# A change to a kernel

A Trainium2 kernel in raw Bass. Each change is traced through the code before it is run; then its result is given, and at the end why.

## The inputs

From the reference program:

~~~python
kernel_name = 'mk_macaron_d2_jaxref_r8_3f34ee'
~~~

The reference program's inputs, by name, type and shape:

~~~text
L0_attn_X: float32 [8, 256, 128]
L0_attn_Wq: float32 [128, 1024]
L0_attn_Wk: float32 [128, 256]
L0_attn_Wv: float32 [128, 256]
L0_attn_Wo: float32 [1024, 128]
L0_ffn_Wg: float32 [128, 8]
L0_ffn_bg: float32 [8]
L0_ffn_W0: float32 [8, 128, 512]
L0_ffn_b0: float32 [8, 512]
L0_ffn_W1: float32 [8, 128, 512]
L0_ffn_b1: float32 [8, 512]
L0_ffn_W2: float32 [8, 512, 128]
L0_ffn_b2: float32 [8, 128]
L1_attn_w: float32 [128]
L1_attn_u: float32 [128]
L1_attn_rk: float32 [128]
L1_attn_rv: float32 [128]
L1_attn_rr: float32 [128]
L1_attn_crk: float32 [128]
L1_attn_crr: float32 [128]
L1_attn_Wk: float32 [128, 128]
L1_attn_Wv: float32 [128, 128]
L1_attn_Wr: float32 [128, 128]
L1_attn_Wck: float32 [512, 128]
L1_attn_Wcv: float32 [128, 512]
L1_attn_Wcr: float32 [128, 128]
L1_attn_ln1_g: float32 [128]
L1_attn_ln1_b: float32 [128]
L1_attn_ln2_g: float32 [128]
L1_attn_ln2_b: float32 [128]
L1_ffn_W1: float32 [8, 128, 512]
L1_ffn_b1: float32 [8, 512]
L1_ffn_W2: float32 [8, 512, 128]
L1_ffn_b2: float32 [8, 128]
L1_ffn_gate_W: float32 [128, 8]
L1_ffn_shared_W: float32 [128, 128]
L1_ffn_shared_b: float32 [128]
L1_ffn_gamma: float32 [128]
L1_ffn_beta: float32 [128]
~~~

## The kernel

This version passes the check below. Parts that the changes do not touch are left out, as marked.

~~~python
import concourse.bass as bass
from concourse import mybir
from contextlib import ExitStack
F32 = mybir.dt.float32
R32 = mybir.dt.float32r
U32 = mybir.dt.uint32
I32 = mybir.dt.int32
ALU = mybir.AluOpType
ACT = mybir.ActivationFunctionType
AX = mybir.AxisListType
P = 128
B, T, D = 8, 256, 128
NT = B * T // P
NBLK = 4
TPB = NT // NBLK
BC = TPB * P
E = 8
HC = 4
EPS = 1e-5
TS = P
NTILE = (2 * NT * P + E * (TS - 1)) // TS
NA = -(-NTILE // 2) * 2
SLOTS_BASE = 2 * NT * P
WSLOTS, XSLOTS, PIECES, LAG = 5, 6, 4, 3
BEHIND = 3
PLACES, PLAG, OUT, HIDS = 7, 7, 4, 12
# ... lines 27 to 45 left out
class Moe:
    def __init__(self, name, gated):
        self.name, self.gated = name, gated
        self.ups = 2 if gated else 1
        self.cols = GLU_COLS if gated else MLP_COLS
        self.places = WSLOTS if gated else PLACES
# ... lines 52 to 55 left out
        self.combine_scale = 0.5 if gated else 1.0
        self.func = ACT.Silu if gated else ACT.Gelu
def turns_of(slots, i):
    return len(range(i, NTILE, slots))
def signals_of_one_use(kind, what):
    if kind in ("glu", "mlp"):
        per = {"_up": HC * NTILE, "_act": HC * NTILE, "_hid": HC * NTILE, "_dn": HC * NTILE, "_gT": NTILE, "_xt": NTILE,
               "_ysb": NTILE, "_yT": NTILE, "_yo": NTILE, "_xn_out": 16 * NBLK, "_logits": 1, "_scattered": 16 * NTILE, "_incl": 1, "_offs": 1,
               "_te": 1, "_pos": 1, "_onehot": PIECES, "_table": 1, "_idx": 1, "_gap": 1, "_tanh": 1}
        places = WSLOTS if kind == "glu" else PLACES
        for i in range(places):
            per[f"_w_in{i}"] = 16 * turns_of(places, i)
        for i in range(XSLOTS):
# ... lines 69 to 78 stand in the diff
    def shared(self, what):
        return self.kind in ("glu", "mlp") and what not in OF_ONE_KIND
    def __add__(self, what):
        return ("moe" if self.shared(what) else self.kind) + what
    def at(self, what, value):
        return value + (self.moe_use if self.shared(what) else self.use) * signals_of_one_use(self.kind, what)
def later(value):
    return not isinstance(value, int) or value > 0
def build_program(nc, x_in, glu_pack, glu_gate, glu_gate_b, mlp_pack, mlp_gate, mlp_shared, mlp_rows,
                  attn_pack, rwkv_pack, rwkv_cols, out, stages=("glu", "attn", "glu", "mlp", "rwkv", "mlp")):
    ctx = ExitStack()
    with ctx:
        def sb(name, shape, dt=F32):
            return ctx.enter_context(nc.sbuf_tensor(name, shape, dt))
        sems = {}
        def sem(name):
            if name not in sems:
                sems[name] = ctx.enter_context(nc.semaphore(name))
            return sems[name]
        x_tok = sb("x_tok", [P, NT, D])
# ... lines 99 to 112 stand in the diff
        xn_tok = sb("xn_tok", [P, 2, TPB, D])
        xn_dram = nc.dram_tensor("xn_rows", [NT * P, D], F32)
        v_rows = nc.dram_tensor("v_rows", [2 * NBLK * 2 * XAW, 256], F32)
        y_dram = nc.dram_tensor("y_rows", [NTILE * TS, D], F32)
        banks = [ctx.enter_context(nc.psum_tensor(f"bank{i}", [P, 512], F32)) for i in range(8)]
# ... lines 118 to 137 left out
        shared_raw = sb("shared_raw", [P, D + 1])
        shared_row = sb("shared_row", [1, TPB * D])
        half_gamma = sb("half_gamma", [P, D])
        half_beta = sb("half_beta", [P, D])
# ... lines 142 to 163 left out
        w_tok = sb("w_tok", [P, 2, NT])
# ... lines 165 to 175 left out
        xm_tok, xT_sb, wt, eq_a, oh_a, oh_b, xg, xt, act_ring, hid, yt, yo, y_in, sh_tok, mix_w, cv_w = shared_place(
# ... lines 177 to 195 left out
        (xa, xb_f, xin, kf, vf, rf, mm, t1, t2, ss, aa, qf, zf, relu, kc, sig, outs) = shared_place(
            ("xa", [P, 2, 2, T + 1], F32), ("xb", [P, 2, 2, T + 1], F32), ("xin", [P, NT, D], F32),
            ("kf", [P, B, T], F32), ("vf", [P, B, T], F32), ("rf", [P, B, T], F32), ("mm", [P, B, T + 1], F32),
            ("t1", [P, B, T], F32), ("t2", [P, B, T], F32), ("ss", [P, B, T + 1], F32), ("aa", [P, B, T + 1], F32),
            ("qf", [P, B, T], F32), ("zf", [P, B, T], F32), ("relu", [P, 2, BC], F32), ("kc", [P, 4, BC], F32), ("sig", [P, 2, BC], F32),
            ("outs", [P, 2, BC], F32))
        order = [(Stage(kind, stages[:n].count(kind), sum(k in ("glu", "mlp") for k in stages[:n])), kind)
                 for n, kind in enumerate(stages)]
        def prepared(n):
            return n > 0 and order[n][1] == "rwkv" and order[n - 1][1] == "mlp"
        def feeds(n):
            return n + 1 < len(order) and prepared(n + 1)
        def x_done(n):
            return sem("x_loaded") if n < 0 else sem(order[n][0] + "_x_done")
# ... lines 210 to 212 left out
        def link(ins):
            chain[0] += 1
            ins.then_inc(sem("dve_chain"), 1)
            nc.vector.wait_ge(sem("dve_chain"), chain[0])
        block = ctx.enter_context(nc.Block())
        def rstd_pool(pool, st, name, n, slot=0):
            pool.wait_ge(sem(st + name + "_var"), st.at(name + "_var", n + 1))
            pool.tensor_tensor(rstd[:, slot, :], var_eps[:, slot, :], neghalf[:, :], ALU.pow).then_inc(
                sem(st + name + "_rstd"), 1)
# ... lines 222 to 225 left out
        def moments(v, st, name, src, slot=0):
            for t in range(TPB):
                ins = nc.vector.bn_stats(stats[:, slot, t, :], src(t))
            link(ins)
            for t in range(TPB):
                ins = nc.vector.bn_aggr(meanvar[:, slot, t, :], stats[:, slot, t, :])
            link(ins)
            nc.vector.tensor_scalar_add(var_eps[:, slot, :], meanvar[:, slot, :, 1], EPS).then_inc(
                sem(st + name + "_var"), 1)
        def normalise(v, st, name, src, n, slot=0, dst=None):
            v.wait_ge(sem(st + name + "_rstd"), st.at(name + "_rstd", n + 1))
            dst = dst or (lambda t: xn_tok[:, slot, t, :])
            for t in range(TPB):
                ins = nc.vector.tensor_scalar(dst(t), src(t), meanvar[:, slot, t, 0:1], rstd[:, slot, t:t + 1],
                                              ALU.subtract, ALU.mult)
            return ins
        def layernorm(v, st, name, src, n, dst=None):
# ... lines 243 to 248 left out
        def tile_weights(sp, n, st, m, j):
# ... lines 250 to 254 left out
            sp.dma_start(weight(m, j, 0, m.cols), pack[:, bass.ds(e * m.cols, m.cols)]).then_inc(
                sem(st + f"_w_in{slot}"), 16)
        def zero_values(sp):
            sp.wait_ge(sem("zero_rows_set"), 1)
            runs = 2 * NBLK * 2
            for first, count in ((0, LEFT), (LEFT + T, XAW - LEFT - T)):
                sp.dma_start(bass.AP(v_rows, first * 256, [[XAW * 256, runs], [256, count], [1, 256]]),
                             zero_rows[0:runs, :].unsqueeze(1).broadcast_to([runs, count, 256])).then_inc(
                    sem("v_zero"), 16)
        def moe_sp(sp, n, st, m):
# ... lines 265 to 278 left out
            sp.wait_ge(sem(st + "_scattered"), st.at("_scattered", 16 * NTILE))
# ... lines 280 to 284 left out
            for b in range(NBLK):
                src = y_dram.ap()[0:2 * NT * P, :].rearrange("(k p t) d -> p k t d", k=2, p=P)[:, :, TPB * b:TPB * (b + 1), :]
                for k in range(2):
                    sp.dma_start(y_in[:, k, TPB * b:TPB * (b + 1), :], src[:, k, :, :]).then_inc(
                        sem(st + f"_y_in{k}{b}"), 16)
        def xg_place(m, j):
            return j if not m.gated else j % XSLOTS
        def gather(pool, n, st, m, j):
            slot = j % XSLOTS
            if j >= XSLOTS and not m.gated:
# ... lines 295 to 301 left out
        def scatter(pool, n, st, m, j):
            pool.wait_ge(sem(st + "_yo"), st.at("_yo", j + 1))
            pool.indirect_dma_start(
                out=y_dram.ap()[0:2 * NT * P, :], out_offset=bass.IndirectOffsetOnAxis(ap=sidx[:, j:j + 1], axis=0),
                in_=yo[:, j, :], in_offset=None, bounds_check=SLOTS_BASE - 1, oob_is_err=False).then_inc(
                sem(st + "_scattered"), 16)
        def attn_weight(i):
            c, rest = divmod(i, 2)
            cols = slice(c * 512, (c + 1) * 512)
            nc.vector.wait_ge(sem("attn_in"), 16)
            if rest:
                nc.vector.wait_ge(sem("attn_w_ready"), i)
                ins = nc.vector.tensor_tensor(al[:, cols], attn_raw[:, cols], ah[:, cols].bitcast(F32), ALU.subtract)
# ... lines 315 to 317 left out
        def moe_pool(pool, n, st, m):
            for b in range(NBLK):
                pool.wait_ge(sem(st + "_in_var"), st.at("_in_var", b + 1))
                pool.tensor_tensor(scale_in[:, b, :], var_eps[:, b % 2, :], neghalf[:, :], ALU.pow).then_inc(
                    sem(st + "_in_rstd"), 1)
            pool.wait_ge(sem(st + "_xn_out"), st.at("_xn_out", 16 * NBLK))
            pool.wait_ge(sem(st + "_idx"), st.at("_idx", 1))
            if not m.gated:
                for j in range(NTILE):
# ... lines 327 to 334 stand in the diff
            for j in range(NTILE):
                if j + XSLOTS < NTILE:
                    gather(pool, n, st, m, j + XSLOTS)
                if j >= BEHIND:
# ... lines 339 to 344 stand in the diff
                act.activation(xT_sb[:, b, :], TRS[b % 2][:, :], ACT.Copy).then_inc(sem(st + "_xT_sb"), 1)
            def norm(b):
                act.wait_ge(sem(st + "_in_shift"), st.at("_in_shift", b + 1))
                for t in range(TPB):
                    ins = act.activation(xm_tok[:, TPB * b + t, :], x_tok[:, TPB * b + t, :], ACT.Identity,
                                         bias=shift_in[:, b, t:t + 1], scale=scale_in[:, b, t:t + 1])
# ... lines 351 to 357 left out
            act.activation(tanh_gap[:, :], gap[:, :], ACT.Tanh, scale=0.5).then_inc(sem(st + "_tanh"), 1)
            if not m.gated:
                for b in range(NBLK):
                    act.wait_ge(sem(st + "_shared"), st.at("_shared", b + 1))
                    act.activation(sh_tok[:, TPB * b:TPB * (b + 1), :],
# ... lines 363 to 368 stand in the diff
                if j >= 2:
                    act.wait_ge(sem(st + "_up"), st.at("_up", HC * (j - 1)))
                act.activation(xt[:, j % 2, :], XT, ACT.Copy).then_inc(sem(st + "_xt"), 1)
            def chunk(j, c):
                k = HC * j + c
# ... lines 374 to 376 left out
                act.activation(act_ring[:, k % 4, :], banks[k % 4][:, 0:TS], m.func,
                               bias=weight(m, j, m.bias_act + c, 1)).then_inc(sem(st + "_act"), 1)
            def tile_out(j):
# ... lines 380 to 382 left out
                act.activation(yt[:, j % 2, :], YD[j % 2], ACT.Identity,
                               bias=weight(m, j, m.bias_out, 1)).then_inc(sem(st + "_ysb"), 1)
# ... lines 385 to 395 left out
        def plain_tiles_act(act, n, st, m):
            def tile_in(j):
# ... lines 398 to 400 left out
                act.activation(xt[:, j % 4, :], turned_in(j), ACT.Copy).then_inc(sem(st + "_xt"), 1)
            def chunk(j, c):
# ... lines 403 to 406 left out
                act.activation(hid[:, k % HIDS, :], banks[j % 3][:, c * TS:(c + 1) * TS], m.func,
                               bias=weight(m, j, m.bias_act + c, 1)).then_inc(sem(st + "_hid"), 1)
            def tile_out(j):
# ... lines 410 to 412 left out
                act.activation(yt[:, j % 3, :], YD[j % 2], ACT.Identity,
                               bias=weight(m, j, m.bias_out, 1)).then_inc(sem(st + "_ysb"), 1)
# ... lines 415 to 424 left out
        def moe_pe(pe, n, st, m):
# ... lines 426 to 440 left out
            if n:
                pe.wait_ge(x_done(n - 1), x_at(n - 1, NBLK))
# ... lines 443 to 457 left out
            def shared(b):
# ... lines 459 to 462 left out
                ins.then_inc(sem(st + "_shared"), 1)
# ... lines 464 to 481 left out
        def gated_tiles_pe(pe, n, st, m):
# ... lines 483 to 488 left out
            def up(j, c):
                k, slot = HC * j + c, j % m.places
                if c == 0:
                    pe.wait_ge(sem(st + "_xt"), st.at("_xt", j + 1))
                    pe.wait_ge(sem(st + f"_w_in{slot}"), st.at(f"_w_in{slot}", 16 * (j // m.places + 1)))
# ... lines 494 to 526 left out
        def plain_tiles_pe(pe, n, st, m):
            def tile_in(j):
                slot = j % XSLOTS
                pe.wait_ge(sem(st + f"_xg_in{slot}"), st.at(f"_xg_in{slot}", 16 * (j // XSLOTS + 1)))
                if j == 2:
                    pe.wait_ge(sem(st + "_shared_act"), st.at("_shared_act", NBLK))
# ... lines 533 to 537 left out
            def up(j, c):
                slot = j % m.places
                if c == 0:
                    pe.wait_ge(sem(st + "_xt"), st.at("_xt", j + 1))
                    pe.wait_ge(sem(st + f"_w_in{slot}"), st.at(f"_w_in{slot}", 16 * (j // m.places + 1)))
                    if j >= 3:
                        pe.wait_ge(sem(st + "_hid"), st.at("_hid", HC * (j - 2)))
                    else:
                        pe.wait_ge(sem(st + "_shared_act"), st.at("_shared_act", j + 1))
# ... lines 547 to 580 left out
        def masks(v):
# ... lines 582 to 598 left out
            nc.vector.tensor_scalar(mask[:, :, :], seen[:, :, :], -1.0, -HIDDEN, ALU.add, ALU.mult).then_inc(
# ... lines 600 to 607 left out
        def moe_dve(v, n, st, m):
            def tokens(b):
                return lambda t: x_tok[:, TPB * b + t, :]
            def enter_moments(b):
                v.wait_ge(x_done(n - 1), x_at(n - 1, b + 1))
                moments(v, st, "_in", tokens(b), b % 2)
            def enter_norm(b):
                v.wait_ge(sem(st + "_in_rstd"), st.at("_in_rstd", b + 1))
                nc.vector.scalar_tensor_tensor(shift_in[:, b, :], meanvar[:, b % 2, :, 0], -1.0, scale_in[:, b, :],
                                               ALU.mult, ALU.mult).then_inc(sem(st + "_in_shift"), 1)
# ... lines 618 to 635 left out
            for k in range(2):
                link(nc.vector.tensor_reduce(top[:, k, :], logits[:, :, :].rearrange(flip), AX.X, ALU.max))
                if k:
                    nc.vector.tensor_tensor(gap[:, :], top[:, 0, :], top[:, 1, :], ALU.subtract).then_inc(
# ... lines 640 to 674 left out
            per = 2 * NT // PIECES
            for i in range(PIECES):
# ... lines 677 to 682 left out
                nc.vector.tensor_tensor(oh_a[:, us, :], eq_a[:, us, :], code[:, us].unsqueeze(2).broadcast_to(hi),
                                        ALU.mult).then_inc(sem(st + "_onehot"), 1)
# ... lines 685 to 690 left out
            link(nc.vector.tensor_scalar(w_tok[:, 1, :], tanh_gap[:, :], -s, s, ALU.mult, ALU.add))
            if not m.gated:
                for b in range(NBLK):
                    tb = slice(TPB * b, TPB * (b + 1))
                    v.wait_ge(sem(st + "_shared_act"), st.at("_shared_act", b + 1))
                    nc.vector.tensor_scalar_mul(sh_tok[:, tb, :], sh_tok[:, tb, :], 0.5)
                    link(nc.vector.tensor_tensor(x_tok[:, tb, :], x_tok[:, tb, :],
                                                 half_beta[:, :].unsqueeze(1).broadcast_to([P, TPB, D]), ALU.add))
            if n == 0:
                constants(v)
            def chunk(j, c):
                k = HC * j + c
                v.wait_ge(sem(st + "_act"), st.at("_act", k + 1))
                if k >= 4:
                    v.wait_ge(sem(st + "_dn"), st.at("_dn", k - 3))
                nc.vector.scalar_tensor_tensor(
                    hid[:, k % 4, :], banks[k % 4][:, TS:2 * TS], weight(m, j, m.bias_lin + c, 1),
                    act_ring[:, k % 4, :], ALU.add, ALU.mult).then_inc(sem(st + "_hid"), 1)
            def tile_out(j):
                v.wait_ge(sem(st + "_yT"), st.at("_yT", j + 1))
                nc.vector.tensor_copy(yo[:, j, :], YO if m.gated else turned_out(j)).then_inc(sem(st + "_yo"), 1)
            late = 2 if m.gated else OUT
            for j in range(NTILE):
                if m.gated:
# ... lines 715 to 718 left out
                if m.gated:
                    chunk(j, 2)
                    chunk(j, 3)
                if n == 0 and 8 <= j < 8 + 2 * OCOL // 512:
                    attn_weight(j - 8)
                if feeds(n) and 8 <= j < 8 + 11:
# ... lines 725 to 761 stand in the diff
        NI = len(ITEMS)
        def evacuated(number, by_dve):
            whole, rest = divmod(number, NI)
            mine = [x[0] == "K" if by_dve else x[0] != "K" for x in ITEMS]
            return whole * sum(mine) + sum(mine[:rest])
# ... lines 767 to 795 left out
        def attn_pool(pool, n, st, m):
            if n:
                pool.wait_ge(x_done(n - 1), x_at(n - 1, NBLK))
# ... lines 799 to 805 left out
            def normal(u):
                pool.wait_ge(sem(st + "_rowinv"), st.at("_rowinv", u + 1))
                pr = probs[0:ROWS, u % 4, :, :]
                pool.tensor_tensor(pr, pr, rowinv[0:ROWS, u % 4, :].unsqueeze(2).broadcast_to([ROWS, 8, KEYS]),
                                   ALU.mult).then_inc(sem(st + "_probs"), 1)
# ... lines 811 to 818 left out
        def attn_act(act, n, st, m):
            def enter(i):
# ... lines 821 to 823 left out
                act.activation(xa_h[:, :], banks[7][:, :], ACT.Copy).then_inc(sem(st + "_xh"), 1)
# ... lines 825 to 851 left out
            def turned(u):
# ... lines 853 to 855 left out
                act.activation(probsT[:, u % 2, :], banks[2 + u % 2][:, 0:4 * ROWS], ACT.Copy).then_inc(
                    sem(st + "_probsT_read"), 1)
            def mixed(u):
                i, q = u // QB, u % QB
                act.wait_ge(sem(st + "_y"), st.at("_y", u + 1))
                if q == 0 and i:
                    act.wait_ge(sem(st + "_wo_T"), st.at("_wo_T", i))
                act.activation(y_sb[:, :, :, q * QW:(q + 1) * QW].rearrange("p s j w -> p (s j) w"),
                               banks[4][:, 0:4 * ROWS].rearrange("p (g w) -> p g w", w=QW), ACT.Copy).then_inc(
                    sem(st + "_y_read"), 1)
            def leave(i):
                act.wait_ge(sem(st + "_wo_T"), st.at("_wo_T", i + 1))
                act.activation(wo_T[:, :], banks[7][:, :], ACT.Copy).then_inc(sem(st + "_wo_T_read"), 1)
# ... lines 869 to 895 left out
        def attn_pe(pe, n, st, m):
            def enter(i):
# ... lines 898 to 900 left out
                if i >= 3:
                    pe.wait_ge(x_done(n), x_at(n, i - 2))
# ... lines 903 to 951 left out
            def mix(u):
                i, q = u // QB, u % QB
                if q % VG == 0:
                    per = 128 if q == 0 else 64
                    pe.wait_ge(sem(st + f"_v_in{i % 2}{q // VG}"), per * (i // 2 + 1))
# ... lines 957 to 965 left out
            def leave(i):
                pe.wait_ge(sem(st + "_y_read"), st.at("_y_read", QB * (i + 1)))
                pe.wait_ge(sem(st + "_xl"), st.at("_xl", min(i + 3, NBLK)))
                if i:
                    pe.wait_ge(x_done(n), x_at(n, i))
# ... lines 971 to 978 left out
            if n:
                pe.wait_ge(x_done(n - 1), x_at(n - 1, NBLK))
# ... lines 981 to 1007 left out
        def attn_dve(v, n, st, m):
            def enter(i):
                v.wait_ge(x_done(n - 1), x_at(n - 1, i + 1))
# ... lines 1011 to 1015 left out
            def low(i):
                v.wait_ge(sem(st + "_xh"), st.at("_xh", i + 1))
                nc.vector.tensor_tensor(xa_l[:, :], banks[7][:, :], xa_h[:, :].bitcast(F32), ALU.subtract).then_inc(
# ... lines 1019 to 1043 left out
            def centre(u):
# ... lines 1045 to 1049 left out
                nc.vector.tensor_tensor(scores[0:ROWS, u % 2, :, :], sc,
                                        rowmax[0:ROWS, u % 2, :].unsqueeze(2).broadcast_to(wide),
                                        ALU.subtract).then_inc(sem(st + "_centred"), 1)
# ... lines 1053 to 1059 left out
            def leave(i):
                v.wait_ge(sem(st + "_wo"), st.at("_wo", i + 1))
                xb = x_tok[:, TPB * i:TPB * (i + 1), :]
                nc.vector.tensor_tensor(xb, xb, banks[7][:, :].rearrange("p (t d) -> p t d", d=D),
                                        ALU.add).then_inc(x_done(n), 1)
# ... lines 1065 to 1096 left out
        def rwkv_weight(i):
            nc.vector.wait_ge(sem("rwkv_in"), 16)
            if i < 10:
                side, j = divmod(i, 5)
                lo, hi = ((KW, VW), (VW, RW), (RW, CKW), (CKW, CRW), (CRW, CVW))[j]
                scale = mix_cols[:, C_RK + j:C_RK + j + 1] if side == 0 else one_minus[:, j:j + 1]
                ins = nc.vector.tensor_scalar_mul(mix_w[:, side, lo:hi], rwkv_in[:, lo:hi], scale)
# ... lines 1104 to 1106 left out
        def rwkv_sp(sp, n, st, m):
            if not prepared(n):
                if n:
                    sp.wait_ge(x_done(n - 1), x_at(n - 1, NBLK))
                rwkv_raw(sp)
        def seqs(b):
            return slice(2 * b, 2 * b + 2)
# ... lines 1114 to 1131 stand in the diff
                pool.tensor_tensor(zf[:, seqs(b), :], vf[:, seqs(b), :], aa[:, seqs(b), 0:T], ALU.subtract)
                pool.tensor_tensor(vf[:, seqs(b), :], vf[:, seqs(b), :], aa[:, seqs(b), 0:T], ALU.add).then_inc(
                    sem(st + "_va"), 1)
            def second_power(b):
                rstd_pool(pool, st, "_ln2", b, 2)
            def outer_residual(b):
# ... lines 1138 to 1151 stand in the diff
                outer_residual(b)
        def rwkv_act(act, n, st, m):
            def enter(b):
                act.wait_ge(sem(st + "_xaT"), st.at("_xaT", b + 1))
                if b >= 2:
                    act.wait_ge(sem(st + "_kvr"), st.at("_kvr", 3 * (b - 1)))
                act.activation(xa[:, b % 2, :, 1:T + 1], two(banks[6][:, :]), ACT.Identity, scale=mix_cols[:, C_G1:C_G1 + 1],
                               bias=mix_cols[:, C_B1:C_B1 + 1]).then_inc(sem(st + "_xa"), 1)
            def take(b, j):
                dst, scale = ((kf, 1.0), (vf, 0.25), (rf, 1.0))[j]
                act.wait_ge(sem(st + "_kvr"), st.at("_kvr", 3 * b + j + 1))
                act.activation(dst[:, seqs(b), :], two(banks[j][:, :]), ACT.Copy, scale=scale).then_inc(
                    sem(st + "_kvr_read"), 1)
            def decays(b, r):
                act.wait_ge(sem(st + "_clip"), st.at("_clip", CLIPS.index((b, r)) + 1))
                act.activation(t1[:, seqs(b), :], t1[:, seqs(b), :], ACT.Exp, scale=-1.0)
# ... lines 1168 to 1171 left out
            def shares(b):
                act.wait_ge(sem(st + "_clip"), st.at("_clip", CLIPS.index((b, 1)) + 1))
                act.activation(qf[:, seqs(b), :], kf[:, seqs(b), :], ACT.Tanh, scale=0.5, bias=half_u[:, :]).then_inc(
                    sem(st + "_q"), 1)
            def gate(b):
                act.wait_ge(sem(st + "_kvr_read"), st.at("_kvr_read", 3 * b + 3))
                act.activation(rf[:, seqs(b), :], rf[:, seqs(b), :], ACT.Tanh, scale=0.5).then_inc(sem(st + "_gate"), 1)
            def second(b):
# ... lines 1180 to 1182 left out
                act.activation(xb_f[:, b % 2, :, 1:T + 1], two(banks[6][:, :]), ACT.Identity,
                               scale=mix_cols[:, C_G2:C_G2 + 1], bias=mix_cols[:, C_B2:C_B2 + 1]).then_inc(
# ... lines 1185 to 1193 left out
            def out_gate(b):
                act.wait_ge(sem(st + "_cr"), st.at("_cr", b + 1))
                if b >= 2:
                    act.wait_ge(sem(st + "_out"), st.at("_out", b - 1))
                act.activation(sig[:, b % 2, :], banks[2][:, :], ACT.Tanh, scale=0.5).then_inc(sem(st + "_sig"), 1)
# ... lines 1199 to 1258 left out
        def rwkv_pe(pe, n, st, m):
# ... lines 1260 to 1271 left out
            def project(b, j):
# ... lines 1273 to 1276 left out
                shifted(banks[j][:, :], slice(c, c + P), xa[:, b % 2, :, :]).then_inc(sem(st + "_kvr"), 1)
# ... lines 1278 to 1290 left out
            def up(b, c):
# ... lines 1292 to 1295 left out
                shifted(banks[3 + k % 2][:, :], slice(CKW + c * P, CKW + (c + 1) * P), xb_f[:, b % 2, :, :]).then_inc(
# ... lines 1297 to 1309 left out
            def down(b, c):
                k = HC * b + c
                pe.wait_ge(sem(st + "_kc"), st.at("_kc", k + 1))
                if c == 0 and b:
                    pe.wait_ge(sem(st + "_out"), st.at("_out", b))
                for t in range(TPB):
                    ins = nc.tensor.matmul(banks[5][:, t * P:(t + 1) * P], kc[:, k % 4, t * P:(t + 1) * P],
# ... lines 1317 to 1323 stand in the diff
            enter(0)
            project(0, 0)
            project(0, 1)
            project(0, 2)
            enter(1)
# ... lines 1329 to 1352 left out
                    second(b + 1)
                down(b, 2)
                down(b, 3)
        CLIPS = [(0, 0), (1, 0), (0, 1), (2, 0), (1, 1), (3, 0), (2, 1), (3, 1)]
        def rwkv_dve(v, n, st, m):
# ... lines 1358 to 1373 stand in the diff
                if b:
# ... lines 1375 to 1381 stand in the diff
                gap = kf[:, seqs(b), :]
                nc.vector.tensor_scalar_max(t1[:, seqs(b), :], gap, 0.0)
                nc.vector.tensor_scalar_min(t2[:, seqs(b), :], gap, 0.0).then_inc(sem(st + "_clip"), 1)
            def peaks(b):
                if b == 0:
                    v.wait_ge(sem(st + "_pad"), st.at("_pad", 5))
                v.wait_ge(sem(st + "_kvr_read"), st.at("_kvr_read", 3 * b + 1))
                for s in range(2 * b, 2 * b + 2):
                    ins = nc.vector.tensor_tensor_scan(mm[:, s, 1:T + 1], kf[:, s, :], w_cols, NEG_INF, ALU.max, ALU.add)
                link(ins)
                link(nc.vector.tensor_tensor(kf[:, seqs(b), :], kf[:, seqs(b), :], mm[:, seqs(b), 0:T], ALU.subtract))
                clips(b)
            def sums(b):
                v.wait_ge(sem(st + "_decay0"), st.at("_decay0", b + 1))
                for s in range(2 * b, 2 * b + 2):
                    ins = nc.vector.tensor_tensor_scan(ss[:, s, 1:T + 1], t1[:, s, :], t2[:, s, :], 1.0, ALU.mult, ALU.add)
                ins.then_inc(sem(st + "_ss"), 1)
            def gaps(b):
                v.wait_ge(sem(st + "_ln_ss"), st.at("_ln_ss", b + 1))
                link(nc.vector.tensor_tensor(kf[:, seqs(b), :], kf[:, seqs(b), :], qf[:, seqs(b), :], ALU.subtract))
                clips(b)
            def mixes(b):
                v.wait_ge(sem(st + "_decay1"), st.at("_decay1", b + 1))
                v.wait_ge(sem(st + "_kvr_read"), st.at("_kvr_read", 3 * b + 2))
                link(nc.vector.tensor_tensor(t2[:, seqs(b), :], t2[:, seqs(b), :], vf[:, seqs(b), :], ALU.mult))
                for s in range(2 * b, 2 * b + 2):
                    ins = nc.vector.tensor_tensor_scan(aa[:, s, 1:T + 1], t1[:, s, :], t2[:, s, :], 0.0, ALU.mult, ALU.add)
                ins.then_inc(sem(st + "_aa"), 1)
            def gated(b):
# ... lines 1411 to 1413 left out
                link(nc.vector.tensor_tensor(z, z, qf[:, seqs(b), :], ALU.mult))
                link(nc.vector.tensor_tensor(z, z, vf[:, seqs(b), :], ALU.add))
                v.wait_ge(sem(st + "_gate"), st.at("_gate", b + 1))
                nc.vector.scalar_tensor_tensor(z, rf[:, seqs(b), :], 1.0, z, ALU.add, ALU.mult).then_inc(sem(st + "_z"), 1)
            def first_sum(b):
                v.wait_ge(sem(st + "_zT"), st.at("_zT", b + 1))
                v.wait_ge(sem(st + "_xin"), st.at("_xin", b + 1))
                x1 = xin[:, TPB * b:TPB * (b + 1), :]
                nc.vector.tensor_tensor(x1, x1, banks[7][:, :].rearrange("p (t d) -> p t d", d=D), ALU.add).then_inc(
                    sem(st + "_x1"), 1)
                v.wait_ge(sem(st + "_x1"), st.at("_x1", b + 1))
                moments(v, st, "_ln2", lambda t: xin[:, TPB * b + t, :], 2)
            def second_norm(b):
                if b:
                    v.wait_ge(sem(st + "_xbT"), st.at("_xbT", b))
                normalise(v, st, "_ln2", lambda t: xin[:, TPB * b + t, :], b, 2,
                          lambda t: xn_tok[:, 1, t, :]).then_inc(sem(st + "_ln2_norm"), 1)
            def leave(b):
                v.wait_ge(sem(st + "_cv"), st.at("_cv", HC * (b + 1)))
                v.wait_ge(sem(st + "_sig"), st.at("_sig", b + 1))
                nc.vector.scalar_tensor_tensor(outs[:, b % 2, :], sig[:, b % 2, :], 1.0, banks[5][:, :], ALU.add,
                                               ALU.mult).then_inc(sem(st + "_out"), 1)
                v.wait_ge(sem(st + "_out"), st.at("_out", b + 1))
                v.wait_ge(sem(st + "_x_x1"), st.at("_x_x1", b + 1))
                xb = x_tok[:, TPB * b:TPB * (b + 1), :]
                nc.vector.tensor_tensor(xb, xb, outs[:, b % 2, :].rearrange("p (t d) -> p t d", d=D), ALU.add).then_inc(
                    x_done(n), 1)
# ... lines 1441 to 1454 stand in the diff
            norm_in(3)
            sums(1)
            mixes(0)
            peaks(2)
            gated(0)
# ... lines 1460 to 1464 left out
            peaks(3)
            gated(1)
# ... lines 1467 to 1472 left out
            gated(2)
# ... lines 1474 to 1477 left out
            gated(3)
# ... lines 1479 to 1483 left out
        GLU, MLP = Moe("glu", True), Moe("mlp", False)
# ... lines 1485 to 1489 left out
        def _(sp):
# ... lines 1491 to 1495 left out
            sp.dma_start(gate_bias[:, :], glu_gate_b.broadcast_to([P, E])).then_inc(sem("first_gate_in"), 16)
            sp.dma_start(gate_raw["mlp"][:, :], mlp_gate).then_inc(sem("small_in"), 16)
            sp.dma_start(shared_raw[:, :], mlp_shared).then_inc(sem("small_in"), 16)
            sp.dma_start(half_gamma[:, :], mlp_rows[0:1, :].broadcast_to([P, D])).then_inc(sem("small_in"), 16)
            sp.dma_start(half_beta[:, :], mlp_rows[1:2, :].broadcast_to([P, D])).then_inc(sem("small_in"), 16)
# ... lines 1501 to 1505 left out
            for b in range(NBLK):
                sp.wait_ge(x_done(len(order) - 1), x_at(len(order) - 1, b + 1))
                sp.dma_start(out.rearrange("b (t p) d -> p (b t) d", p=P)[:, TPB * b:TPB * (b + 1), :],
                             x_tok[:, TPB * b:TPB * (b + 1), :]).then_inc(sem("stored"), 16)
# ... lines 1510 to 1555 left out
def _layout(i):
# ... lines 1557 to 1561 left out
    def pack(ups, down, biases):
        per = []
# ... lines 1564 to 1566 left out
        return np.ascontiguousarray(np.concatenate(per, axis=1))
# ... lines 1568 to 1594 left out
~~~

## The check

Each version is built for the chip and then run in the instruction-level simulator with its race detector on. The run must end, and the outputs must be finite and agree with the reference within bounds. A version can fail by a data race, a semaphore race, a deadlock, NaN or inf, wrong values, a read of memory that it has not written, or a refusal by the build. The simulator fills memory that was never written with NaN and refuses most reads of bytes that still belong to an earlier tile. The race detector takes semaphore waits and drains, with what follows from them, as order. Queue order serves between TensorE's matmuls and transposes, except in the row-tile case below; on another engine it does not order a compute instruction's write after an earlier compute instruction's read, whatever the distance. It also counts as data races, when nothing orders them, two engines on one PSUM bank and 32-partition quadrant, reads included; two matmuls from different row tiles of one tiling mode into one bank and quadrant; and two Pool instructions in which different Q7 cores both read or both write the same 16 partitions, the cores being counted from each operand's start partition. A wait on an engine's compute instruction covers its earlier compute instructions. Most reads of SBUF or PSUM bytes last written under another tensor's name are refused, padding included.

## Change 1, to the kernel above

~~~diff
--- before.py
+++ after.py
@@ -69,10 +69,12 @@
             per[f"_xg_in{i}"] = 16 * turns_of(XSLOTS, i)
         for b in range(NBLK):
             per[f"_y_in0{b}"] = per[f"_y_in1{b}"] = 16
+        per["_y_first"] = per["_y_sum"] = NBLK - 1
         return per.get(what, NBLK)
     return NBLK
-OF_ONE_KIND = ("_act", "_shared", "_shared_act", "_out_var", "_out_rstd") + tuple(f"_w_in{i}" for i in range(PLACES)) + tuple(
-    f"_y_in{k}{b}" for k in range(2) for b in range(NBLK)) + ("_scattered", "_pos")
+OF_ONE_KIND = ("_act", "_shared", "_shared_act", "_out_var", "_out_rstd", "_out_shift", "_out_norm", "_out_gamma") + tuple(
+    f"_w_in{i}" for i in range(PLACES))
+OUT_SLOT, IN_SLOT, SLOTS = 3, 3 + NBLK, 3 + 2 * NBLK
 class Stage:
     def __init__(self, kind, use, moe_use):
         self.kind, self.use, self.moe_use = kind, use, moe_use
@@ -99,14 +101,14 @@
         ident = sb("ident", [P, P])
         one = sb("one", [P, 1])
         neghalf = sb("neghalf", [P, TPB])
-        stats = sb("stats", [P, 3, TPB, 6])
-        meanvar = sb("meanvar", [P, 3, TPB, 2])
-        var_eps = sb("var_eps", [P, 3, TPB])
-        rstd = sb("rstd", [P, 3, TPB])
+        stats = sb("stats", [P, SLOTS, TPB, 6])
+        meanvar = sb("meanvar", [P, SLOTS, TPB, 2])
+        var_eps = sb("var_eps", [P, SLOTS, TPB])
+        rstd = sb("rstd", [P, SLOTS, TPB])
         scale_in = sb("scale_in", [P, NBLK, TPB])
         shift_in = sb("shift_in", [P, NBLK, TPB])
-        var2 = sb("var2", [P, 2, 2, TPB])
-        rstd2 = sb("rstd2", [P, 2, 2, TPB])
+        var2 = sb("var2", [P, NBLK, 2, TPB])
+        rstd2 = sb("rstd2", [P, NBLK, 2, TPB])
         mix_cols = sb("mix_cols", [P, N_COLS])
         one_minus = sb("one_minus", [P, 5])
         half_u = sb("half_u", [P, 1])
@@ -327,8 +329,17 @@
                     gather(pool, n, st, m, j)
                 for j in range(NTILE):
                     scatter(pool, n, st, m, j)
-                for b in range(NBLK):
-                    rstd_pool(pool, st, "_out", b, b % 2)
+                sums_pool(pool, n, st, m)
+                if not feeds(n):
+                    power, gamma = plain_tail_pool(pool, n, st)
+                    power(0)
+                    power(1)
+                    gamma(0)
+                    power(2)
+                    gamma(1)
+                    power(3)
+                    gamma(2)
+                    gamma(3)
                 return
             for j in range(XSLOTS):
                 gather(pool, n, st, m, j)
@@ -339,6 +350,69 @@
                     scatter(pool, n, st, m, j - BEHIND)
             for j in range(NTILE - BEHIND, NTILE):
                 scatter(pool, n, st, m, j)
+            sums_pool(pool, n, st, m)
+        def tail_block(b):
+            return slice(TPB * b, TPB * (b + 1))
+        def sums_pool(pool, n, st, m):
+            onto = x_tok if m.gated else sh_tok
+            for b in range(1, NBLK):
+                tb = tail_block(b)
+                pool.wait_ge(sem(st + "_y_first"), st.at("_y_first", b))
+                pool.tensor_tensor(onto[:, tb, :], onto[:, tb, :], y_in[:, 0, tb, :], ALU.add).then_inc(
+                    sem(st + "_y_sum"), 1)
+        def plain_tail_pool(pool, n, st):
+            def power(b):
+                rstd_pool(pool, st, "_out", b, OUT_SLOT + b)
+            def gamma(b):
+                tb = tail_block(b)
+                pool.wait_ge(sem(st + "_out_norm"), st.at("_out_norm", b + 1))
+                pool.tensor_tensor(sh_tok[:, tb, :], sh_tok[:, tb, :],
+                                   half_gamma[:, :].unsqueeze(1).broadcast_to([P, TPB, D]), ALU.mult).then_inc(
+                    sem(st + "_out_gamma"), 1)
+            return power, gamma
+        def tail_act(act, n, st, m):
+            for b in range(1, NBLK):
+                act.wait_ge(sem(st + f"_y_in0{b}"), st.at(f"_y_in0{b}", 16))
+                for t in range(TPB * b, TPB * (b + 1)):
+                    ins = act.activation(y_in[:, 0, t, :], y_in[:, 0, t, :], ACT.Copy, scale=w_tok[:, 0, t:t + 1])
+                ins.then_inc(sem(st + "_y_first"), 1)
+            if m.gated:
+                return
+            for b in range(NBLK):
+                act.wait_ge(sem(st + "_out_shift"), st.at("_out_shift", b + 1))
+                for t in range(TPB):
+                    at = sh_tok[:, TPB * b + t, :]
+                    ins = act.activation(at, at, ACT.Identity, bias=shift_in[:, b, t:t + 1],
+                                         scale=rstd[:, OUT_SLOT + b, t:t + 1])
+                ins.then_inc(sem(st + "_out_norm"), 1)
+        def mixed(v, n, st, m, b):
+            onto = x_tok if m.gated else sh_tok
+            for k in range(2):
+                if k == 0 and b:
+                    v.wait_ge(sem(st + "_y_sum"), st.at("_y_sum", b))
+                    continue
+                v.wait_ge(sem(st + f"_y_in{k}{b}"), st.at(f"_y_in{k}{b}", 16))
+                for t in range(TPB * b, TPB * (b + 1)):
+                    ins = nc.vector.scalar_tensor_tensor(onto[:, t, :], y_in[:, k, t, :], w_tok[:, k, t:t + 1],
+                                                         onto[:, t, :], ALU.mult, ALU.add)
+                if k == 0:
+                    link(ins)
+            return ins
+        def plain_tail_dve(v, n, st, m):
+            def out_moments(b):
+                link(mixed(v, n, st, m, b))
+                moments(v, st, "_out", lambda t: sh_tok[:, TPB * b + t, :], OUT_SLOT + b)
+            def out_shift(b):
+                v.wait_ge(sem(st + "_out" + "_rstd"), st.at("_out_rstd", b + 1))
+                nc.vector.scalar_tensor_tensor(shift_in[:, b, :], meanvar[:, OUT_SLOT + b, :, 0], -1.0,
+                                               rstd[:, OUT_SLOT + b, :], ALU.mult, ALU.mult).then_inc(
+                    sem(st + "_out_shift"), 1)
+            def out_add(b):
+                tb = tail_block(b)
+                v.wait_ge(sem(st + "_out_gamma"), st.at("_out_gamma", b + 1))
+                nc.vector.tensor_tensor(x_tok[:, tb, :], x_tok[:, tb, :], sh_tok[:, tb, :], ALU.add).then_inc(
+                    x_done(n), 1)
+            return out_moments, out_shift, out_add
         def moe_act(act, n, st, m):
             def enter(b):
                 act.wait_ge(sem(st + "_xT"), st.at("_xT", b + 1))
@@ -363,6 +437,7 @@
                                    banks[b][:, :].rearrange("p (t d) -> p t d", d=D), ACT.Gelu).then_inc(
                         sem(st + "_shared_act"), 1)
             (gated_tiles_act if m.gated else plain_tiles_act)(act, n, st, m)
+            tail_act(act, n, st, m)
         def gated_tiles_act(act, n, st, m):
             def tile_in(j):
                 act.wait_ge(sem(st + "_gT"), st.at("_gT", j + 1))
@@ -725,37 +800,25 @@
                     rwkv_weight(j - 8)
             for j in range(NTILE - late, NTILE):
                 tile_out(j)
-            def mixed(b):
-                for k in range(2):
-                    v.wait_ge(sem(st + f"_y_in{k}{b}"), st.at(f"_y_in{k}{b}", 16))
-                    for t in range(TPB * b, TPB * (b + 1)):
-                        onto = x_tok if m.gated else sh_tok
-                        ins = nc.vector.scalar_tensor_tensor(onto[:, t, :], y_in[:, k, t, :], w_tok[:, k, t:t + 1],
-                                                             onto[:, t, :], ALU.mult, ALU.add)
-                    if k == 0:
-                        link(ins)
-                return ins
             if m.gated:
                 for b in range(NBLK):
-                    mixed(b).then_inc(x_done(n), 1)
+                    mixed(v, n, st, m, b).then_inc(x_done(n), 1)
                 return
-            def out_moments(b):
-                link(mixed(b))
-                moments(v, st, "_out", lambda t: sh_tok[:, TPB * b + t, :], b % 2)
-            def out_norm(b):
-                tb = slice(TPB * b, TPB * (b + 1))
-                spread = [P, TPB, D]
-                link(normalise(v, st, "_out", lambda t: sh_tok[:, TPB * b + t, :], b, b % 2,
-                               lambda t: sh_tok[:, TPB * b + t, :]))
-                link(nc.vector.tensor_tensor(sh_tok[:, tb, :], sh_tok[:, tb, :],
-                                             half_gamma[:, :].unsqueeze(1).broadcast_to(spread), ALU.mult))
-                nc.vector.tensor_tensor(x_tok[:, tb, :], x_tok[:, tb, :], sh_tok[:, tb, :], ALU.add).then_inc(
-                    x_done(n), 1)
+            if feeds(n):
+                return
+            out_moments, out_shift, out_add = plain_tail_dve(v, n, st, m)
             out_moments(0)
-            for b in range(NBLK):
-                if b + 1 < NBLK:
-                    out_moments(b + 1)
-                out_norm(b)
+            out_moments(1)
+            out_shift(0)
+            out_moments(2)
+            out_shift(1)
+            out_add(0)
+            out_moments(3)
+            out_shift(2)
+            out_add(1)
+            out_shift(3)
+            out_add(2)
+            out_add(3)
         def attn_items(i):
             return ((), (), ("V0", "V1"), ("K0", "K1"), ("Q0", "Q1"), ("Q2", "Q3"), ("Q4", "Q5"), ("Q6",), ("Q7",))
         ITEMS = [x for slot in attn_items(0) for x in slot]
@@ -1114,18 +1177,18 @@
         def two(ap):
             return ap.rearrange("p (s t) -> p s t", s=2)
         def rwkv_pool(pool, n, st, m):
-            if n:
+            if n and not prepared(n):
                 pool.wait_ge(x_done(n - 1), x_at(n - 1, NBLK))
             def first_powers(b):
                 pool.wait_ge(sem(st + "_in_var"), st.at("_in_var", b + 1))
-                pool.tensor_tensor(rstd2[:, b % 2, :, :], var2[:, b % 2, :, :],
+                pool.tensor_tensor(rstd2[:, b, :, :], var2[:, b, :, :],
                                    neghalf[:, :].unsqueeze(1).broadcast_to([P, 2, TPB]), ALU.pow).then_inc(
                     sem(st + "_in_rstd"), 1)
             def residual(b):
                 pool.wait_ge(sem(st + "_in_rstd"), st.at("_in_rstd", b + 1))
                 for t in range(TPB):
-                    ins = pool.tensor_scalar(xin[:, TPB * b + t, :], x_tok[:, TPB * b + t, :], meanvar[:, b % 2, t, 0:1],
-                                             rstd2[:, b % 2, 0, t:t + 1], ALU.subtract, ALU.mult)
+                    ins = pool.tensor_scalar(xin[:, TPB * b + t, :], x_tok[:, TPB * b + t, :],
+                                             meanvar[:, IN_SLOT + b, t, 0:1], rstd2[:, b, 0, t:t + 1], ALU.subtract, ALU.mult)
                 ins.then_inc(sem(st + "_xin"), 1)
             def sum_and_difference(b):
                 pool.wait_ge(sem(st + "_aa"), st.at("_aa", b + 1))
@@ -1138,14 +1201,32 @@
                 pool.wait_ge(sem(st + "_x1"), st.at("_x1", b + 1))
                 xb, x1 = x_tok[:, TPB * b:TPB * (b + 1), :], xin[:, TPB * b:TPB * (b + 1), :]
                 pool.tensor_tensor(xb, xb, x1, ALU.add).then_inc(sem(st + "_x_x1"), 1)
+            if prepared(n):
+                power, gamma = plain_tail_pool(pool, n - 1, order[n - 1][0])
+                power(0)
+                power(1)
+                gamma(0)
+                power(2)
+                gamma(1)
             first_powers(0)
             for x, value in ((xa[:, :, :, 0:1], 0.0), (xb_f[:, :, :, 0:1], 0.0), (mm[:, :, 0:1], NEG_INF),
                              (ss[:, :, 0:1], 1.0), (aa[:, :, 0:1], 0.0)):
                 pool.memset(x, value).then_inc(sem(st + "_pad"), 1)
-            residual(0)
-            for b in range(1, NBLK):
-                first_powers(b)
-                residual(b)
+            if prepared(n):
+                power(3)
+                gamma(2)
+                first_powers(1)
+                gamma(3)
+                first_powers(2)
+                residual(0)
+                first_powers(3)
+                for b in range(1, NBLK):
+                    residual(b)
+            else:
+                residual(0)
+                for b in range(1, NBLK):
+                    first_powers(b)
+                    residual(b)
             for b in range(NBLK):
                 sum_and_difference(b)
                 second_power(b)
@@ -1317,7 +1398,7 @@
                                            cv_w[:, c * P:(c + 1) * P], start=c == 0 and t == 0,
                                            stop=c == HC - 1 and t == TPB - 1)
                 ins.then_inc(sem(st + "_cv"), 1)
-            if n:
+            if n and not prepared(n):
                 pe.wait_ge(x_done(n - 1), x_at(n - 1, NBLK))
             pe.wait_ge(sem("rwkv_w_ready"), 11)
             pe.wait_ge(sem(st + "_pad"), st.at("_pad", 5))
@@ -1358,16 +1439,14 @@
             w_cols = mix_cols[:, C_W:C_W + 1].broadcast_to([P, T])
             def stats_in(b):
                 v.wait_ge(x_done(n - 1), x_at(n - 1, b + 1))
-                if b >= 2:
-                    v.wait_ge(sem(st + "_xin"), st.at("_xin", b - 1))
                 for t in range(TPB):
-                    ins = nc.vector.bn_stats(stats[:, b % 2, t, :], x_tok[:, TPB * b + t, :])
+                    ins = nc.vector.bn_stats(stats[:, IN_SLOT + b, t, :], x_tok[:, TPB * b + t, :])
                 link(ins)
                 for t in range(TPB):
-                    ins = nc.vector.bn_aggr(meanvar[:, b % 2, t, :], stats[:, b % 2, t, :])
+                    ins = nc.vector.bn_aggr(meanvar[:, IN_SLOT + b, t, :], stats[:, IN_SLOT + b, t, :])
                 link(ins)
-                nc.vector.tensor_scalar_add(var2[:, b % 2, 0, :], meanvar[:, b % 2, :, 1], EPS)
-                nc.vector.tensor_scalar(var2[:, b % 2, 1, :], meanvar[:, b % 2, :, 1], 1.0 + EPS, EPS * EPS, ALU.mult,
+                nc.vector.tensor_scalar_add(var2[:, b, 0, :], meanvar[:, IN_SLOT + b, :, 1], EPS)
+                nc.vector.tensor_scalar(var2[:, b, 1, :], meanvar[:, IN_SLOT + b, :, 1], 1.0 + EPS, EPS * EPS, ALU.mult,
                                         ALU.add).then_inc(sem(st + "_in_var"), 1)
             def norm_in(b):
                 v.wait_ge(sem(st + "_in_rstd"), st.at("_in_rstd", b + 1))
@@ -1375,7 +1454,7 @@
                     v.wait_ge(sem(st + "_xaT"), st.at("_xaT", b))
                 for t in range(TPB):
                     ins = nc.vector.tensor_scalar(xn_tok[:, 0, t, :], x_tok[:, TPB * b + t, :],
-                                                  meanvar[:, b % 2, t, 0:1], rstd2[:, b % 2, 1, t:t + 1],
+                                                  meanvar[:, IN_SLOT + b, t, 0:1], rstd2[:, b, 1, t:t + 1],
                                                   ALU.subtract, ALU.mult)
                 ins.then_inc(sem(st + "_ln1_norm"), 1)
             def clips(b):
@@ -1441,14 +1520,37 @@
             if not prepared(n):
                 for i in range(11):
                     rwkv_weight(i)
-            stats_in(0)
-            norm_in(0)
-            stats_in(1)
-            stats_in(2)
-            norm_in(1)
-            peaks(0)
-            stats_in(3)
-            norm_in(2)
+            if prepared(n):
+                out_moments, out_shift, out_add = plain_tail_dve(v, n - 1, order[n - 1][0], MLP)
+                out_moments(0)
+                out_moments(1)
+                out_shift(0)
+                out_moments(2)
+                out_shift(1)
+                out_add(0)
+                stats_in(0)
+                out_moments(3)
+                out_shift(2)
+                out_add(1)
+                out_shift(3)
+                norm_in(0)
+                stats_in(1)
+                out_add(2)
+                stats_in(2)
+                norm_in(1)
+                peaks(0)
+                out_add(3)
+                stats_in(3)
+                norm_in(2)
+            else:
+                stats_in(0)
+                norm_in(0)
+                stats_in(1)
+                stats_in(2)
+                norm_in(1)
+                peaks(0)
+                stats_in(3)
+                norm_in(2)
             sums(0)
             peaks(1)
             gaps(0)
~~~

### Trace

1. Hunks in order.
 - Counts: `_y_first`, `_y_sum` are 3 per use. `OF_ONE_KIND` loses `_y_in..`, `_scattered`, `_pos` and gains `_out_shift`, `_out_norm`, `_out_gamma`. `OUT_SLOT`=3, `IN_SLOT`=7, `SLOTS`=11.
 - Buffers: `stats`, `meanvar`, `var_eps`, `rstd` grow from 3 to 11 slots; `var2`, `rstd2` from 2 to 4.
 - Pool: `sums_pool` for both MoE kinds; `plain_tail_pool` at the end or inside `rwkv_pool`.
 - ACT: `tail_act` scales `y_in[:,0]` for blocks 1 to 3, then normalises `sh_tok`.
 - DVE: `mixed` rewritten; the tail is split into `out_moments`, `out_shift`, `out_add`, and for `feeds(n)` moves into `rwkv_dve`.
 - rwkv: Pool and PE drop the `x_done` wait when prepared; `stats_in` loses its `_xin` wait; the opening is interleaved.

2. Space: stats add 8*4*6*4 = 768 B, meanvar 256, var_eps and rstd 128 each, var2 and rstd2 64 each: 1408 B per partition. The total cannot be formed; the growth is small.

3. Semaphore counts. Do the now shared names agree in both kinds? `_y_in0b` is 16 and `_scattered` is 16*39 = 624 per use, both from the shared `moe_sp` and `scatter`. `_pos` has 1 in the table. Uses follow one another: SP waits for the full `_scattered` of one use before issuing its `y_in`, and the next use's scatters need x from `x_done`, which follows those loads. `_y_first` rises 1, 2, 3 for b = 1, 2, 3, Pool waits for b, and `mixed` waits `_y_sum` b: consistent, with offset 3*moe_use. The `_out_*` names fall to NBLK = 4 per mlp use. The counts hold.

4. First summand. ACT `act.activation(y_in[:, 0, t, :], ..., scale=w_tok[:, 0, t:t + 1])` waits `_y_in0b`. Who orders w_tok? DVE writes it before its `_yo`; Pool scatters after `_yo`; SP loads after all scatters. That chain reaches ACT. Pool then adds onto `sh_tok` (or `x_tok` in glu). Does DVE's 0.5 multiply of `sh_tok` precede it? It is earlier on DVE than the `_yo` increments Pool waited for, and each block's following `x_tok` add is linked. DVE `mixed` for b=0 does k=0, `link`, k=1; for b=1..3 it waits `_y_sum` b, then k=1. Each of 16 token columns receives both summands once. For glu, earlier readers of `x_tok` (bn_stats, ACT `norm`) feed the tiles, so they end before Pool writes. Closed by `_y_first` and `_y_sum`.

5. Operand legality. Pool operands are all in SBUF, starting at partition 0, so each core keeps its own partitions. ACT takes a `[128,1]` scale and bias; the Trainium skill states on its ScalarE page that both may be per-partition pointer operands. Copy with a pointer scale is the less usual form; nothing printed refuses it.

6. Normalisation. `out_moments(b)` links the sum, bn_stats and bn_aggr, then increments `_out_var`; Pool's `power(b)` fills `rstd[3+b]`; `out_shift` waits `_out_rstd`, writes `shift_in[:, b]` as -mean*rstd. Can ACT read rstd unordered? It waits `_out_shift`, after DVE's wait on rstd: ordered. Does overwriting `shift_in` race ACT's entry `norm`? DVE's `_yT` waits lie behind ACT's later `_ysb`, so those reads are done. ACT gives sh*rstd - mean*rstd, Pool multiplies by half_gamma, DVE adds to `x_tok`, where half_beta already sits. Values equal the old formula.

7. Deadlock, final mlp. DVE: m0 m1 s0 m2 s1 a0 m3 s2 a1 s3 a2 a3. Pool: p0 p1 g0 p2 g1 p3 g2 g3. s0 needs p0; a0 needs g0, which follows p1 (m1 done) and ACT norm 0 (s0 done). s2 needs p2 after g0; a1 needs g1 after s1; s3 needs p3 after g1 and m3; a3 needs g3 after s3. No cycle.

8. Deadlock, mlp into rwkv. DVE: m0 m1 s0 m2 s1 a0 st0 m3 s2 a1 s3 n0 st1 a2 st2 n1 peaks0 a3 st3 n2. Pool: p0 p1 g0 p2 g1 fp0, pads, p3 g2 fp1 g3 fp2 res0 fp3. st0 waits x_done 1, from a0. fp0 needs st0; g1 needs s1. s3 needs p3, whose `_out_var` 4 came from m3. n0 needs fp0. a2 needs g2, after s2 and p3. n1 needs fp1 (st1 done) and `_xaT` 1 from PE, which has pads and n0. peaks0 needs ACT's `take(0,0)`; ACT must leave `tail_act`, whose last wait is `_out_shift` 4 from s3, earlier on DVE. a3 needs g3, after fp1. n2 needs fp2 (st2 done). The later n3 needs fp3: st3 done, res0 needs only `_in_rstd` 1. It runs through.

9. Removed waits. `stats_in` dropped `_xin` since slots were `b % 2`; now `IN_SLOT + b` and `var2[:, b]` are separate from slots 0 to 6, so no reuse in this single rwkv stage. Pool `residual(b)` reads `x_tok` after `_in_rstd` b+1, its own wait covering `_in_var`, hence a(b). PE's dropped wait: it still waits `_pad` 5, which lies after g1, thus after ACT norm 1, after all tile work; bank 6 and banks 0 to 2 therefore have no open mlp reader.

10. Overlay. Both tensor lists go through `shared_place`, and pads, `xin`, `xa`, `mm`, `kf` are now written while `sh_tok` block 3 is still live. Do bytes overlap? The placement lines are left out; in listed order rwkv's early writes end with `aa` at about 8224 + 4*8192 + 8224 + 2*8192 + 2*8224 = 82048 B. Before `sh_tok` stand `xm_tok` 8192, `xT_sb` about 8192, `wt` at least 5*1536*4 = 30720, `hid` 6144, `yo` 39*512 = 19968, `y_in` 16384: 89600 B without xg, xt, yt, act_ring or the one-hots. So `sh_tok` lies above these writes. Later ones (`qf` onward) follow: ACT's `log_sum` and the shares come after DVE's a3. `y_in` is last read in m3, on DVE, while kf and mm writes come after; pads come after g1, and p3 follows them, yet pads reach only into `aa`, under 82048; `y_in` begins above 73216 on this floor, and xg with at least 39*512 more (`xg_place` returns j) lifts it to 93184. The lower tensors are finished by step 9's order, `yo` by the completed scatters.

11. Names. Inner `mixed(u)` in `attn_act` shadows only locally; `MLP` in `rwkv_dve` is bound before the engine bodies run. The moved tail passes `order[n - 1][0]`, the right Stage.

12. The riskiest new access is rwkv's pad memset and early writes during the open mlp tail. The `_out_norm` wait in gamma(1) orders them after tile work, and the offsets keep them from `sh_tok` and `y_in`. No fault remains in the printed lines; the forecast is a pass, with residual doubt over the left-out placement.

Verdict before the run: it passes the check (chance of passing: 83 in 100).

### Result

The version passed the check. It also gave the right result on a Trainium2 chip.

## Why change 1 passed

A near version deadlocked:

~~~text
DeadlockException: Deadlock detected!
simulate(): machine quiescent with 30 timeline(s) still parked — deadlock:
  core 0 I-12016: parked on SemWait { wait: SyncWait { sync_type: semaphore, id: 175, ant_name: Some("rwkv_pad"), wait_mode: sem_ge_imm, wait_value: Some(5), wait_reg: None }, receive_overhead_ns: 12 }
  core 0 I-15599: parked on SemWait { wait: SyncWait { sync_type: semaphore, id: 248, ant_name: Some("mlp_out_rstd"), wait_mode: sem_ge_imm, wait_value: Some(1), wait_reg: None }, receive_overhead_ns: 7 }
[cut]
~~~

From that version to this one:

~~~diff
--- before.py
+++ after.py
@@ -404,5 +404,5 @@
                 moments(v, st, "_out", lambda t: sh_tok[:, TPB * b + t, :], OUT_SLOT + b)
             def out_shift(b):
-                v.wait_ge(sem(st + "_out_rstd"), st.at("_out_rstd", b + 1))
+                v.wait_ge(sem(st + "_out" + "_rstd"), st.at("_out_rstd", b + 1))
                 nc.vector.scalar_tensor_tensor(shift_in[:, b, :], meanvar[:, OUT_SLOT + b, :, 0], -1.0,
                                                rstd[:, OUT_SLOT + b, :], ALU.mult, ALU.mult).then_inc(
~~~

The most fragile point is a semaphore name. `Stage.__add__` tests the single string added to `st`, using `what not in OF_ONE_KIND`. `"_out_rstd"` is in that tuple, so `st + "_out_rstd"` gives `mlp_out_rstd`. The bare `"_out"` is not in it, so `st + name + "_rstd"`, evaluated left to right in `rstd_pool`, gives `moe_out` and then `moe_out_rstd`. Pool therefore increments `moe_out_rstd`.

The passing `out_shift` waits on `sem(st + "_out" + "_rstd")`, the same semaphore. Its value, `st.at("_out_rstd", b + 1)`, counts 4 per mlp use, which matches because only mlp stages run `rstd_pool` with `"_out"`. The kernel before the change waited in `normalise` with the same `st + name + "_rstd"`, which protected it.

The near version wrote `st + "_out_rstd"`. In the printed code nothing increments `mlp_out_rstd`, and the message shows I-15599 parked on it at value 1, the first `out_shift(0)`. From there `_out_shift` never rises, ACT's `_out_norm` never rises, and Pool stops in `gamma(0)` before the memsets. That explains I-12016 parked on `rwkv_pad` at 5, likely the TensorE wait. The deciding rule comes from the code, and the message confirms it.

The trace in hindsight. The forecast was right. Steps 7 and 8 carry the pass: the DVE, Pool and ACT orders recount without a cycle. Yet step 6 took "Can ACT read rstd unordered? It waits `_out_shift`, after DVE's wait on rstd" without resolving which semaphore the wait names, and steps 3, 7 and 8 count values only. They would have read the near version as sound too. Step 10 rests on the left-out placement and on guessed shapes for `wt`, `xT_sb`, `hid`, `yo` and `xg`; step 4 rests on the unprinted write of `w_tok[:, 0]`, and step 6 on unprinted TensorE waits. The pass settles the overlay doubt for the simulator, and the chip run gave the right result.

To carry over. Where semaphore names are built by an overloaded `+` that chooses a prefix from its argument, expand the full name at the increment and at each new wait, piece by piece, before counting values.
